# A change to a kernel

A Trainium2 kernel in raw Bass. Each change is traced through the code before it is run; then its result is given, and at the end why.

## The inputs

From the reference program:

~~~python
kernel_name = 'mk_decoder_preln_d2_seqx_r8_05be36'
~~~

The reference program's inputs, by name, type and shape:

~~~text
x: float32 [16, 64, 256]
ctx_1024: float32 [16, 64, 128]
mask_BxS2_bf1: bool [16, 64]
L0_attn_W_in: float32 [1280, 256]
L0_attn_W_dt: float32 [512, 128]
L0_attn_b_dt: float32 [512]
L0_attn_conv_w: float32 [512, 1, 4]
L0_attn_conv_b: float32 [512]
L0_attn_A_log: float32 [512, 16]
L0_attn_D_param: float32 [512]
L0_attn_W_out: float32 [256, 512]
L0_xattn_Wq: float32 [256, 2048]
L0_xattn_Wk: float32 [128, 2048]
L0_xattn_Wv: float32 [128, 2048]
L0_xattn_Wo: float32 [2048, 256]
L0_xattn_gq: float32 [128]
L0_xattn_gk: float32 [128]
L0_ffn_w_router: float32 [2, 256]
L0_ffn_w_fc: float32 [2, 1024, 256]
L0_ffn_w_proj: float32 [2, 256, 1024]
L1_attn_Wqkv: float32 [768, 256]
L1_attn_b_qkv: float32 [768]
L1_attn_Wout: float32 [256, 256]
L1_attn_b_out: float32 [256]
L1_xattn_Wq: float32 [256, 2048]
L1_xattn_Wk: float32 [128, 1024]
L1_xattn_Wv: float32 [128, 1024]
L1_xattn_Wo: float32 [2048, 256]
L1_ffn_w_gate: float32 [1024, 256]
L1_ffn_w_up: float32 [1024, 256]
L1_ffn_w_down: float32 [256, 1024]
~~~

## The kernel

This version passes the check below. Parts that the changes do not touch are left out, as marked.

~~~python
from contextlib import ExitStack
import concourse.bass as bass
from concourse import mybir
F32 = mybir.dt.float32
BF16 = mybir.dt.bfloat16
U8 = mybir.dt.uint8
ALU = mybir.AluOpType
ACT = mybir.ActivationFunctionType
AX = mybir.AxisListType
B, S, D = 16, 64, 256
TOK = B * S
NT = TOK // 128
KH = D // 128
HALF = TOK // 2
EPS = 1e-5
DI, DXB, DST, DCONV, DTR = 512, 64, 16, 4, 128
NK = DI // 128
CD, HD, NH = 128, 128, 16
NKV = 8
HID = 1024
HB = HID // 128
HDS = D // NH
M_X, M_B, M_C, M_DT = DI, 2 * DI, 2 * DI + DXB, 3 * DI + DXB
M_COLS = M_DT + DTR
MAGIC = 1.5 * 2.0 ** 23
NEG = -1e30
QSCALE = float(HD) ** -0.5
LOG1P_SPLIT = 2.0 ** -8
class Counted:
    def __init__(self, sem):
        self.sem, self.n = sem, 0
# ... lines 32 to 41 left out
def program(nc, io, out):
    ctx = ExitStack()
    with ctx:
        def sb(name, shape, dt=F32):
            return ctx.enter_context(nc.sbuf_tensor(name, shape, dt))
        sems = {}
        def sem(name):
            if name not in sems:
                sems[name] = ctx.enter_context(nc.semaphore(name))
            return sems[name]
        ident = sb("ident", [128, 128])
        identb = sb("identb", [128, 128], BF16)
        ones = sb("ones", [128, 128])
        sel_b = sb("sel_b", [96, 32, 128], BF16)
        sel_c = sb("sel_c", [96, 4, 128], BF16)
# ... lines 57 to 66 left out
        a_log = sb("a_log", [128, NK, DST])
        mpar = sb("mpar", [128, NK, 8])
        qkb = sb("qkb", [128, 4])
        ps = ctx.enter_context(nc.psum_tensor("ps", [128, 8, 512], F32))
        region = {"A": sb("region_a", [128, 48 * 256]), "B": sb("region_b", [128, 48 * 256]),
                  "C": sb("region_c", [128, 64 * 256])}
        def view(name, kb, shape, dt=F32, rows=128):
            size = 4 if dt == F32 else 2 if dt == BF16 else 1
            n = 1
            for d in shape:
                n *= d
            a = int(kb * 256)
            words = n * size // 4
            v = region[name][0:rows, a:a + words]
            if dt != F32:
                v = v.bitcast(dt)
            if len(shape) == 2:
                v = v.rearrange("p (a b) -> p a b", b=shape[1])
            if len(shape) == 3:
                v = v.rearrange("p (a b c) -> p a b c", b=shape[1], c=shape[2])
            return v
        eps_col = small[:, 0:1]
        one_col = small[:, 1:2]
        gq_col, gk_col, g_col = small[:, 3:4], small[:, 4:5], small[:, 5:6]
        m_win = view("B", 0, [KH, M_COLS])
        m_wdt = view("B", 14, [DI])
        m_wout = view("B", 16, [NK, D])
        m_sb = view("B", 20, [2, TOK], BF16, 96)
        m_sc = view("B", 24, [4, TOK], BF16, 96)
        m_part = [view("B", 32 + 2 * i, [TOK], BF16) for i in range(3)]
        m_rest = view("B", 38, [TOK])
        m_dtl = view("B", 42, [TOK])
        m_da = [view("C", 4 * i, [B, S]) for i in range(2)]
        m_dbu = [view("C", 8 + 4 * i, [TOK]) for i in range(2)]
        m_h = [view("C", 16 + 4 * i, [TOK]) for i in range(2)]
        m_hc = [view("C", 24 + 4 * i, [TOK]) for i in range(2)]
        m_u = view("C", 32, [TOK])
        m_delta = view("C", 36, [B, S])
        m_du = view("C", 40, [TOK])
        m_zs = view("C", 44, [TOK])
        m_yg = view("C", 48, [NK, TOK])
        wq = view("A", 0, [KH, NH * HD])
        wk = view("A", 16, [NH * HD])
        wvT = view("A", 24, [NH, CD])
# ... lines 111 to 162 left out
        t_r = view("C", 40, [HID])
        def tiles2(a):
            return ps[:, a, :].rearrange("p (t n) -> p t n", t=2)
        def pair(a):
            return ps[:, a:a + 2, :].rearrange("p a n -> p (a n)")
        def spread(col8):
            return col8.unsqueeze(2).to_broadcast([128, NT, S])
        def head_order(layer):
            order = [(("wvo", i, 0), "dve") for i in range(NH // 2)]
            if layer == 1:
                order += [(("wqk", i, 0), "act") for i in range(NH // 2)]
            for i in range(NH // 2 + 1):
                if i < NH // 2:
                    for a in range(2):
                        order += [(("q", 2 * i + a, c), "act") for c in range(2)]
                        if layer == 0:
                            order += [(("k", 2 * i + a, c), "act") for c in range(2)]
                            order += [(("ss", 2 * i + a, c), "act") for c in range(2)]
                            order += [(("qn", 2 * i + a, 0), "act")]
                if i >= 1:
                    order += [(("pT", i - 1, a), "dve") for a in range(2)]
                    order += [(("o", i - 1, n), "act") for n in range(4)]
            return order
        TURNS = [work_turns(head_order(0)), work_turns(head_order(1))]
        block = ctx.enter_context(nc.Block())
        @block.sync
        def _(sp):
            def load(dst, src, name):
                sp.dma_start(dst, src).then_inc(sem(name), 16)
            for g in range(4):
                load(x[:, 2 * g:2 * g + 2, :], io["x"][:, 2 * g:2 * g + 2, :], f"ld_rows{g}")
# ... lines 194 to 201 left out
            load(m_wout, io["m_wout"], "ld_m")
            load(wvT, io["x0_wvT"], "ld_x0")
            load(wo, io["x0_wo"], "ld_x0")
            load(wq, io["x0_wq"], "ld_x0")
            load(wk, io["x0_wk"], "ld_x0")
            load(ctxT[:, :], io["ctxT"], "ld_x0")
            load(ctxn[:, :, :], io["ctxn"], "ld_x0")
            for k in range(-1, NK):
                sp.wait_ge(sem("m_parts"), k + 2)
                if k < 0:
                    for part in range(3):
                        for a in range(2):
                            load(m_sb[32 * part:32 * part + 32, a, :], m_part[part][32 * a:32 * a + 32, :], "ld_sb")
                    sp.wait_ge(sem("ld_sb"), 96)
                else:
                    if k > 0:
                        sp.wait_ge(sem("m_c"), DST * k)
                    for part in range(3):
                        for a in range(4):
                            load(m_sc[32 * part:32 * part + 32, a, :], m_part[part][32 * a:32 * a + 32, :], "ld_sc")
            sp.wait_ge(sem("ln_xn"), 2 * NT)
            for name, dst in (("f_router", f_router), ("f_fc", f_fc), ("f_proj", f_proj)):
                load(dst, io[name], "ld_f")
            load(a_wqkv, io["a_wqkv"], "ld_a")
            load(a_wout, io["a_wout"], "ld_a")
            sp.wait_ge(sem("ln_xn"), 3 * NT)
            load(a_bias, io["a_bias"], "ld_a")
            load(a_bv, io["a_bv"].partition_broadcast(128), "ld_a")
            load(a_bo, io["a_bo"].partition_broadcast(128), "ld_a")
            for name, dst in (("x1_wvT", wvT1), ("x1_wo", wo1), ("x1_wqT", wqT1), ("x1_wkT", wkT1)):
                load(dst, io[name], "ld_x1")
            sp.wait_ge(sem("ln_xn"), 4 * NT)
            for i, name in enumerate(("t_gate", "t_up", "t_down")):
                load(t_w[i], io[name], "ld_t")
            sp.wait_ge(sem("ln_xn"), 5 * NT)
            load(mask_u8, io["mask"].partition_broadcast(128), "ld_x1m")
            for t in range(NT):
                sp.wait_ge(sem("y_done"), t + 1)
                sp.dma_start(out[:, t, :], x[:, t, :]).then_inc(sem("st_out"), 16)
            sp.wait_ge(sem("st_out"), 16 * NT)
        @block.gpsimd
        def _(pool):
# ... lines 244 to 251 left out
            for i in range(3):
# ... lines 253 to 255 left out
                pool.wait_ge(step.sem, step.n)
                pool.tensor_scalar(t_wq[i], t_w[i], MAGIC, None, ALU.subtract).then_inc(sem("t_wq"), 1)
        @block.scalar
        def _(act):
            step = Counted(sem("act_step"))
            def after(ins):
                step.on(ins)
                act.wait_ge(step.sem, step.n)
            def norm_rows(ln, transposed=True):
                for g in range(4):
                    act.wait_ge(sem("ln_var"), 4 * ln + g + 1)
                    r = rstd[:, 2 * g:2 * g + 2]
                    after(act.activation(r, mv[:, 2 * g:2 * g + 2, 1], ACT.Ln, bias=eps_col))
                    act.activation(r, r, ACT.Exp, scale=-0.5).then_inc(sem("ln_rstd"), 1)
                if transposed:
                    for g in range(4):
                        act.wait_ge(sem("ln_tr"), 4 * ln + g + 1)
                        act.activation(xnT[:, :, 256 * g:256 * g + 256], tiles2(g), ACT.Copy)\
                            .then_inc(sem("ln_T"), 1)
            def exp_tables():
                act.preload_act_table_set("natural_log_exp_and_others")
            exp_tables()
            act.wait_ge(sem("ready"), 1)
            norm_rows(0)
            act.wait_ge(sem("ld_const"), 160)
            act.activation(a_log[:, :, :], a_log[:, :, :], ACT.Exp).then_inc(sem("m_aexp"), 1)
            def split(bank, rows):
                p0, p1 = m_part[0][0:rows], m_part[1][0:rows]
                act.activation(p0, pair(bank)[0:rows], ACT.Copy).then_inc(sem("m_p0"), 1)
            for k in range(NK):
                base = 6 + 4 * (k - 1) if k else 0
                if k == 0:
                    act.wait_ge(sem("m_proj"), 1)
                    act.activation(m_dtl, pair(0), ACT.Copy).then_inc(sem("m_dtl"), 1)
                    act.wait_ge(sem("m_proj"), 2)
                    split(2, 64)
                    act.wait_ge(sem("m_r1"), 1)
                    act.activation(m_part[1][0:64], m_rest[0:64], ACT.Copy).then_inc(sem("m_p1"), 1)
                    base = 2
                    act.wait_ge(sem("ld_sb"), 96)
                else:
                    act.wait_ge(sem("ld_sc"), 192 * k)
                act.wait_ge(sem("m_proj"), base + 1)
                split(4, 128)
                act.wait_ge(sem("m_r1"), k + 2)
                act.activation(m_part[1], m_rest, ACT.Copy).then_inc(sem("m_p1"), 1)
                act.wait_ge(sem("m_proj"), base + 3)
                act.activation(m_zs, pair(2), ACT.Silu).then_inc(sem("m_zs"), 1)
                act.wait_ge(sem("m_conv"), k + 1)
                act.activation(m_u, m_h[0], ACT.Silu, bias=mpar[:, k, 4:5]).then_inc(sem("m_u"), 1)
                exp_tables()
                act.wait_ge(sem("m_proj"), base + 4)
                act.wait_ge(sem("m_b2"), 1)
                act.activation(m_dbu[0], pair(4), ACT.Identity, bias=mpar[:, k, 7:8]).then_inc(sem("m_dtx"), 1)
                after(act.activation(m_dbu[1], pair(4), ACT.Abs, bias=mpar[:, k, 7:8]))
                after(act.activation(m_hc[0], m_dbu[1], ACT.Exp, scale=-1.0))
                act.activation(m_hc[1], m_hc[0], ACT.Ln, bias=one_col).then_inc(sem("m_ln"), 1)
                act.wait_ge(sem("m_delta"), k + 1)
                for n in range(DST):
                    u = DST * k + n
                    if u >= 2:
                        act.wait_ge(sem("m_scan"), u - 1)
                    act.activation(m_da[n % 2][:, :, 1:S], m_delta[:, :, 1:S], ACT.Exp,
                                   scale=a_log[:, k, n:n + 1]).then_inc(sem("m_da"), 1)
            def cross(layer):
                turns, tag = TURNS[layer], f"x{layer}"
                filled, freed = sem(tag + "_filled"), sem(tag + "_free_act")
                def bank(job):
                    w = turns[job][0]
                    act.wait_ge(filled, w + 1)
                    return ps[:, 6 + w % 2, :]
                if layer == 1:
                    for i in range(NH // 2):
                        b = bank(("wqk", i, 0))
                        act.activation(wqk[:, 2 * i:2 * i + 2].rearrange("p a b c -> p (a b c)"), b,
                                       ACT.Copy).then_inc(freed, 1)
                def exps(i):
                    act.wait_ge(sem(tag + "_shift"), i + 1)
                    act.activation(sm_e, sm_t, ACT.Exp).then_inc(sem(tag + "_exp"), 1)
                def queries(h):
                    for c in range(2):
                        b = bank(("q", h, c))
                        if layer == 0:
                            act.activation(q_sq[:, c * HALF:c * HALF + HALF], b, ACT.Square)
                            a = h % 2 * TOK + c * HALF
                            act.activation(q_T[:, a:a + HALF], b, ACT.Copy).then_inc(freed, 1)
                        else:
                            dst = q_T.rearrange("p (b a q) -> p b a q", a=2, q=S)[:, 8 * c:8 * c + 8, h % 2, :]
                            act.activation(dst, b.rearrange("p (b q) -> p b q", q=S), ACT.Copy).then_inc(freed, 1)
                def keys(h):
                    if h >= 1:
# ... lines 347 to 421 left out
            for t in range(NT + 1):
# ... lines 423 to 429 left out
                if t >= 1:
                    act.wait_ge(sem("t_htr"), t)
                    act.activation(t_hqT, ps[:, 4, :].bitcast(BF16).rearrange("p (k n) -> p k n", k=HB),
                                   ACT.Copy).then_inc(sem("t_hT"), 1)
        @block.tensor
        def _(pe):
            def norm_rows(ln):
                for g in range(4):
                    pe.wait_ge(sem("ln_xn"), 8 * ln + 2 * g + 2)
                    for k in range(KH):
                        for a in range(2):
                            last = pe.transpose(tiles2(g)[:, k, 128 * a:128 * a + 128],
                                                xn[:, 2 * g + a, 128 * k:128 * k + 128], ident[:, :])
                    last.then_inc(sem("ln_tr"), 1)
                pe.wait_ge(sem("ln_T"), 4 * ln + 4)
            pe.wait_ge(sem("ld_const"), 160)
            norm_rows(0)
            pe.wait_ge(sem("ld_m"), 64)
            def project(bank, lhs, rows=128, rhs=None, halves=KH):
                for c in range(2):
                    for k in range(halves):
                        last = pe.matmul(ps[0:rows, bank + c, :], lhs(k),
                                         (rhs if rhs is not None else xnT[:, k, :])[:, c * HALF:c * HALF + HALF],
                                         start=(k == 0), stop=(k == halves - 1))
                last.then_inc(sem("m_proj"), 1)
            for kk in range(NK):
                if kk == 0:
                    project(0, lambda k: m_win[:, k, M_DT:M_COLS])
                    project(2, lambda k: m_win[:, k, M_B:M_C], 64)
                else:
                    pe.wait_ge(sem("m_scan"), DST * kk)
                    pe.wait_ge(sem("m_hc"), DST * kk)
                project(4, lambda k: m_win[:, k, M_C + 128 * kk:M_C + 128 * kk + 128])
                if kk == 0:
                    pe.wait_ge(sem("m_dtl"), 1)
                project(0, lambda k: m_win[:, k, M_X + 128 * kk:M_X + 128 * kk + 128])
                pe.wait_ge(sem("m_r1"), 1)
                project(2, lambda k: m_win[:, k, 128 * kk:128 * kk + 128])
                pe.wait_ge(sem("m_r1"), kk + 2)
                project(4, lambda k: m_wdt[:, 128 * kk:128 * kk + 128], 128, m_dtl, 1)
                pe.wait_ge(sem("ld_sb"), 96)
                pe.wait_ge(sem("ld_sc"), 192 * (kk + 1))
                def put_b(n):
                    u = DST * kk + n
                    if n >= 2:
                        pe.wait_ge(sem("m_dbu"), u - 1)
                    r = u % 32
                    for c in range(2):
                        last = pe.matmul(ps[:, 2 * (n % 2) + c, :], sel_b[:, r, :],
                                         m_sb[:, u // 32, c * HALF:c * HALF + HALF], start=True, stop=True)
                    last.then_inc(sem("m_b"), 1)
                pe.wait_ge(sem("m_conv"), kk + 1)
                pe.wait_ge(sem("m_zs"), kk + 1)
                put_b(0)
                pe.wait_ge(sem("m_ln"), kk + 1)
                for n in range(DST + 1):
                    u = DST * kk + n
                    if n + 1 < DST:
                        put_b(n + 1)
                    if n < DST:
                        if n >= 1:
                            pe.wait_ge(sem("m_hc"), u)
                        for c in range(2):
                            last = pe.matmul(ps[:, 4 + c, :], sel_c[:, n % 4, :],
                                             m_sc[:, n // 4, c * HALF:c * HALF + HALF], start=True, stop=True)
                        last.then_inc(sem("m_c"), 1)
                    if n >= 1:
                        pe.wait_ge(sem("m_hc"), u)
                        if n == 1 and kk >= 1:
                            pe.wait_ge(sem("m_yd"), kk)
                        for c in range(2):
                            last = pe.matmul(ps[:, 6 + c, :], ident[:, :],
                                             m_hc[(n - 1) % 2][:, c * HALF:c * HALF + HALF],
                                             start=(n == 1), stop=(n == DST))
                        last.then_inc(sem("m_y"), 1)
            pe.wait_ge(sem("m_yg"), NK)
            for t in range(NT):
                for k in range(NK):
                    last = pe.matmul(tiles2(t // 2)[:, t % 2, :], m_yg[:, k, 128 * t:128 * t + 128], m_wout[:, k, :],
                                     start=(k == 0), stop=(k == NK - 1))
                last.then_inc(sem("m_out"), 1)
            def cross(layer):
                turns, tag = TURNS[layer], f"x{layer}"
                by_turn = {w: (by, n) for w, by, n in turns.values()}
                pe.wait_ge(sem("ld_" + tag), 96 if layer == 0 else 64)
                def bank(job):
                    w = turns[job][0]
                    if w >= 2:
# ... lines 518 to 772 left out
        def _(dve):
            step = Counted(sem("dve_step"))
            def after(ins):
                step.on(ins)
                dve.wait_ge(step.sem, step.n)
            def norm_rows(ln, ready=None):
                def scale(g):
                    dve.wait_ge(sem("ln_rstd"), 4 * ln + g + 1)
                    for t in (2 * g, 2 * g + 1):
                        dve.tensor_scalar(xn[:, t, :], x[:, t, :], mv[:, t, 0:1], rstd[:, t:t + 1],
                                          ALU.subtract, ALU.mult).then_inc(sem("ln_xn"), 1)
                for g in range(4):
                    if ln == 0:
                        dve.wait_ge(sem(f"ld_rows{g}"), 16)
                    if ready is not None:
                        dve.wait_ge(ready[0], ready[1][g])
                        after(dve.tensor_tensor(x[:, 2 * g:2 * g + 2, :], tiles2(g), x[:, 2 * g:2 * g + 2, :],
                                                ALU.add))
                    for t in (2 * g, 2 * g + 1):
                        last = dve.bn_stats(stats[:, t, :], x[:, t, :])
                    after(last)
                    for t in (2 * g, 2 * g + 1):
                        last = dve.bn_aggr(mv[:, t, :], stats[:, t, :])
                    last.then_inc(sem("ln_var"), 1)
                    if g >= 1:
                        scale(g - 1)
                scale(3)
            dve.memset(eps_col, EPS)
            dve.memset(one_col, 1.0).then_inc(sem("ready"), 1)
            norm_rows(0)
            for i in range(2):
                after(dve.memset(m_da[i][:, :, 0:1], 0.0))
            dve.wait_ge(sem("ld_const"), 160)
            dve.tensor_scalar(mpar[:, :, 7:8], mpar[:, :, 6:7], 2.0, None, ALU.mult).then_inc(sem("m_b2"), 1)
            dve.wait_ge(sem("m_aexp"), 1)
            after(dve.tensor_scalar(a_log[:, :, :], a_log[:, :, :], -1.0, None, ALU.mult))
            def split(bank, rows, count):
                rest = m_rest[0:rows]
                dve.wait_ge(sem("m_p0"), count)
                dve.tensor_tensor(rest, pair(bank)[0:rows], m_part[0][0:rows], ALU.subtract)\
                    .then_inc(sem("m_r1"), 1)
                dve.wait_ge(sem("m_p1"), count)
                dve.tensor_tensor(m_part[2][0:rows], rest, m_part[1][0:rows], ALU.subtract)\
                    .then_inc(sem("m_parts"), 1)
            for k in range(NK):
                base = 2 if k == 0 else 6 + 4 * (k - 1)
                if k == 0:
                    split(2, 64, 1)
                    dve.wait_ge(sem("ld_sb"), 96)
                else:
                    dve.wait_ge(sem("ld_sc"), 192 * k)
                split(4, 128, k + 2)
                dve.wait_ge(sem("m_proj"), base + 2)
                raw = pair(0).rearrange("p (b t) -> p b t", t=S)
                acc = m_h[0].rearrange("p (b t) -> p b t", t=S)
                after(dve.tensor_scalar(m_h[0], pair(0), mpar[:, k, DCONV - 1:DCONV], None, ALU.mult))
                for lag in range(1, DCONV):
                    ins = dve.scalar_tensor_tensor(out=acc[:, :, lag:], in0=raw[:, :, :S - lag],
                                                   scalar=mpar[:, k, DCONV - 1 - lag:DCONV - lag],
                                                   in1=acc[:, :, lag:], op0=ALU.mult, op1=ALU.add)
                    if lag < DCONV - 1:
                        after(ins)
                ins.then_inc(sem("m_conv"), 1)
                dve.wait_ge(sem("m_ln"), k + 1)
                e, ln1 = m_hc[0], m_hc[1]
                after(dve.tensor_scalar(m_h[1], e, 1.0 / 3.0, -0.5, ALU.mult, ALU.add))
                after(dve.tensor_tensor(m_h[1], m_h[1], e, ALU.mult))
                after(dve.scalar_tensor_tensor(out=m_h[1], in0=m_h[1], scalar=1.0, in1=e, op0=ALU.add, op1=ALU.mult))
                dve.wait_ge(sem("m_u"), k + 1)
                after(dve.tensor_scalar(m_dbu[1], e, LOG1P_SPLIT, None, ALU.is_lt))
                after(dve.copy_predicated(ln1, m_dbu[1].bitcast(mybir.dt.uint32), m_h[1]))
                after(dve.scalar_tensor_tensor(out=m_delta.rearrange("p b t -> p (b t)"), in0=m_dbu[0], scalar=0.0,
                                               in1=ln1, op0=ALU.max, op1=ALU.add))
                dve.tensor_tensor(m_du, m_delta.rearrange("p b t -> p (b t)"), m_u, ALU.mult)\
                    .then_inc(sem("m_delta"), 1)
                dve.wait_ge(sem("m_delta"), k + 1)
                for n in range(DST):
                    u = DST * k + n
                    dve.wait_ge(sem("m_b"), u + 1)
                    dve.tensor_tensor(m_dbu[n % 2], pair(2 * (n % 2)), m_du, ALU.mult).then_inc(sem("m_dbu"), 1)
                    dve.wait_ge(sem("m_dbu"), u + 1)
                    dve.wait_ge(sem("m_da"), u + 1)
                    dve.tensor_tensor_scan(m_h[n % 2], m_da[n % 2].rearrange("p b t -> p (b t)"), m_dbu[n % 2], 0.0,
                                           ALU.mult, ALU.add).then_inc(sem("m_scan"), 1)
                    dve.wait_ge(sem("m_scan"), u + 1)
                    dve.wait_ge(sem("m_c"), u + 1)
                    if u >= 2:
                        dve.wait_ge(sem("m_y"), u - 1)
                    dve.tensor_tensor(m_hc[n % 2], pair(4), m_h[n % 2], ALU.mult).then_inc(sem("m_hc"), 1)
                dve.wait_ge(sem("m_y"), DST * (k + 1))
                dve.scalar_tensor_tensor(out=m_yg[:, k, :], in0=m_u, scalar=mpar[:, k, 5:6], in1=pair(6),
                                         op0=ALU.mult, op1=ALU.add).then_inc(sem("m_yd"), 1)
                dve.wait_ge(sem("m_yd"), k + 1)
                dve.wait_ge(sem("m_zs"), k + 1)
                dve.tensor_tensor(m_yg[:, k, :], m_yg[:, k, :], m_zs, ALU.mult).then_inc(sem("m_yg"), 1)
            def cross(layer):
                turns, tag = TURNS[layer], f"x{layer}"
                filled, freed = sem(tag + "_filled"), sem(tag + "_free_dve")
                def bank(job):
                    w = turns[job][0]
                    dve.wait_ge(filled, w + 1)
                    return ps[:, 6 + w % 2, :]
                for i in range(NH // 2):
                    b = bank(("wvo", i, 0))
                    dve.tensor_copy(wvo[:, 2 * i:2 * i + 2, :], b.rearrange("p (a n) -> p a n", a=2)).then_inc(freed, 1)
                top, den = small[:, 128:144], small[:, 144:160]
                def over_keys(col16):
                    return col16.unsqueeze(2).to_broadcast([128, B, S])
                def shift(i):
                    s = pair(4).rearrange("p (a b) -> p a b", b=S)
                    dve.wait_ge(sem(tag + "_s"), i + 1)
                    if layer == 0:
                        dve.wait_ge(sem("x0_rq"), 2 * i + 2)
                        ins = dve.tensor_tensor(sm_t, s, over_keys(small[:, 112:128]), ALU.mult)
                    else:
                        ins = dve.scalar_tensor_tensor(out=sm_t, in0=s, scalar=QSCALE, in1=mask_add,
                                                       op0=ALU.mult, op1=ALU.add)
                    ins.then_inc(sem(tag + "_t"), 1)
                    dve.wait_ge(sem(tag + "_t"), i + 1)
                    after(dve.tensor_reduce(top, sm_t, AX.X, ALU.max))
                    dve.tensor_tensor(sm_t, sm_t, over_keys(top), ALU.subtract).then_inc(sem(tag + "_shift"), 1)
                def divide(i):
                    dve.wait_ge(sem(tag + "_exp"), i + 1)
                    if layer == 1:
                        after(dve.tensor_tensor(sm_e, sm_e, mask_f, ALU.mult))
                    after(dve.tensor_reduce(den, sm_e, AX.X, ALU.add))
                    if layer == 1:
                        after(dve.tensor_scalar(den, den, 1e-30, None, ALU.max))
                    after(dve.reciprocal(den, den))
                    dve.tensor_tensor(sm_t, sm_e, over_keys(den), ALU.mult).then_inc(sem(tag + "_p"), 1)
                for i in range(NH // 2 + 1):
                    if i >= 1:
                        shift(i - 1)
                        divide(i - 1)
                    if i < NH // 2 and layer == 0:
                        for a in range(2):
                            for c in range(2):
                                cs = slice(c * HALF, c * HALF + HALF)
                                dve.wait_ge(sem("x0_rk"), 2 * (2 * i + a) + c + 1)
                                dve.tensor_tensor(k_T[a][:, cs], k_gain[:, cs], k_rn[:, cs], ALU.mult)\
                                    .then_inc(sem("x0_kT"), 1)
                    if i >= 1:
                        for a in range(2):
                            dve.tensor_copy(p_T[:, a, :], bank(("pT", i - 1, a))).then_inc(freed, 1)
# ... lines 917 to 1048 left out
    def kparts(a):
        return a.reshape(-1, 128, a.shape[1]).transpose(1, 0, 2)
# ... lines 1051 to 1061 left out
    mpar = np.concatenate([i["L0_attn_conv_w"].reshape(DI, DCONV), i["L0_attn_conv_b"][:, None],
                           i["L0_attn_D_param"][:, None], i["L0_attn_b_dt"][:, None], zero], axis=1)
# ... lines 1064 to 1066 left out
    sel_b = np.repeat((row == np.arange(32)[None, :])[:, :, None], 128, axis=2)
    sel_c = row[:, :, None] == 4 * (np.arange(128)[None, None, :] // 16) + np.arange(4)[None, :, None]
# ... lines 1069 to 1100 left out
def kernel(**inputs):
# ... lines 1102 to 1105 left out
    arrays, io = {}, {}
    for name, a in layouts({k: np.asarray(v) for k, v in inputs.items()}).items():
        arrays[f"in_{name}"] = a
        io[name] = nc.dram_tensor(f"in_{name}", a.shape, mybir.dt.from_np(a.dtype), kind="ExternalInput").ap()
    out = nc.dram_tensor("out_x", (128, NT, D), F32, kind="ExternalOutput").ap()
# ... lines 1111 to 1114 left out
~~~

## The check

Each version is built for the chip and then run in the instruction-level simulator with its race detector on. The run must end, and the outputs must be finite and agree with the reference within bounds. A version can fail by a data race, a semaphore race, a deadlock, NaN or inf, wrong values, a read of memory that it has not written, or a refusal by the build. The simulator fills memory that was never written with NaN and refuses most reads of bytes that still belong to an earlier tile.

## Change 1, to the kernel above

~~~diff
--- before.py
+++ after.py
@@ -92,19 +92,17 @@
         m_wdt = view("B", 14, [DI])
         m_wout = view("B", 16, [NK, D])
         m_sb = view("B", 20, [2, TOK], BF16, 96)
-        m_sc = view("B", 24, [4, TOK], BF16, 96)
-        m_part = [view("B", 32 + 2 * i, [TOK], BF16) for i in range(3)]
-        m_rest = view("B", 38, [TOK])
-        m_dtl = view("B", 42, [TOK])
+        m_sc = [view("B", 24 + 8 * i, [4, TOK], BF16, 96) for i in range(2)]
+        m_part = [view("B", 40 + 2 * i, [TOK], BF16) for i in range(3)]
+        m_rest, m_dtl, m_e, m_ln, m_dtx, m_acc = [view("A", 4 * i, [TOK]) for i in range(6)]
         m_da = [view("C", 4 * i, [B, S]) for i in range(2)]
         m_dbu = [view("C", 8 + 4 * i, [TOK]) for i in range(2)]
         m_h = [view("C", 16 + 4 * i, [TOK]) for i in range(2)]
         m_hc = [view("C", 24 + 4 * i, [TOK]) for i in range(2)]
-        m_u = view("C", 32, [TOK])
-        m_delta = view("C", 36, [B, S])
-        m_du = view("C", 40, [TOK])
-        m_zs = view("C", 44, [TOK])
-        m_yg = view("C", 48, [NK, TOK])
+        m_u = view("C", 32, [NK, TOK])
+        m_delta = [view("C", 48 + 4 * i, [B, S]) for i in range(2)]
+        m_du = view("C", 56, [TOK])
+        m_zs = view("C", 60, [TOK])
         wq = view("A", 0, [KH, NH * HD])
         wk = view("A", 16, [NH * HD])
         wvT = view("A", 24, [NH, CD])
@@ -167,6 +165,19 @@
             return ps[:, a:a + 2, :].rearrange("p a n -> p (a n)")
         def spread(col8):
             return col8.unsqueeze(2).to_broadcast([128, NT, S])
+        def proj_no(what, k):
+            if what == "low rank":
+                return 1
+            if what == "B":
+                return 2
+            if k == 0 and what != "z":
+                return {"u": 3, "C": 4, "dt": 5}[what]
+            if what == "z":
+                return 9 + 4 * k if k < NK - 1 else 6 + 4 * k
+            return 5 + 4 * (k - 1) + {"dt": 1, "u": 2, "C": 3}[what]
+        PROJ_PAIR = {"u": 4, "C": 6, "dt": 0}
+        def proj_pair(what, k):
+            return PROJ_PAIR[what] if k == 0 and what != "z" else 6
         def head_order(layer):
             order = [(("wvo", i, 0), "dve") for i in range(NH // 2)]
             if layer == 1:
@@ -202,8 +213,6 @@
             load(m_wout, io["m_wout"], "ld_m")
             load(wvT, io["x0_wvT"], "ld_x0")
             load(wo, io["x0_wo"], "ld_x0")
-            load(wq, io["x0_wq"], "ld_x0")
-            load(wk, io["x0_wk"], "ld_x0")
             load(ctxT[:, :], io["ctxT"], "ld_x0")
             load(ctxn[:, :, :], io["ctxn"], "ld_x0")
             for k in range(-1, NK):
@@ -214,11 +223,15 @@
                             load(m_sb[32 * part:32 * part + 32, a, :], m_part[part][32 * a:32 * a + 32, :], "ld_sb")
                     sp.wait_ge(sem("ld_sb"), 96)
                 else:
-                    if k > 0:
-                        sp.wait_ge(sem("m_c"), DST * k)
+                    if k >= 2:
+                        sp.wait_ge(sem("m_hc"), DST * (k - 1))
                     for part in range(3):
                         for a in range(4):
-                            load(m_sc[32 * part:32 * part + 32, a, :], m_part[part][32 * a:32 * a + 32, :], "ld_sc")
+                            load(m_sc[k % 2][32 * part:32 * part + 32, a, :], m_part[part][32 * a:32 * a + 32, :], "ld_sc")
+            sp.wait_ge(sem("m_delta"), NK)
+            sp.wait_ge(sem("m_u"), NK)
+            load(wq, io["x0_wq"], "ld_x0")
+            load(wk, io["x0_wk"], "ld_x0")
             sp.wait_ge(sem("ln_xn"), 2 * NT)
             for name, dst in (("f_router", f_router), ("f_fc", f_fc), ("f_proj", f_proj)):
                 load(dst, io[name], "ld_f")
@@ -279,44 +292,68 @@
             norm_rows(0)
             act.wait_ge(sem("ld_const"), 160)
             act.activation(a_log[:, :, :], a_log[:, :, :], ACT.Exp).then_inc(sem("m_aexp"), 1)
-            def split(bank, rows):
-                p0, p1 = m_part[0][0:rows], m_part[1][0:rows]
-                act.activation(p0, pair(bank)[0:rows], ACT.Copy).then_inc(sem("m_p0"), 1)
-            for k in range(NK):
-                base = 6 + 4 * (k - 1) if k else 0
+            def done(what, k):
+                act.wait_ge(sem("m_proj"), proj_no(what, k))
+                return pair(proj_pair(what, k))
+            def part0(src, rows, count):
+                if count == 1:
+                    act.wait_ge(sem("ld_sb"), 96)
+                if count >= 2:
+                    act.wait_ge(sem("ld_sc"), 192 * (count - 1))
+                act.activation(m_part[0][0:rows], src[0:rows], ACT.Copy).then_inc(sem("m_p0"), 1)
+            def part1(rows, count):
+                act.wait_ge(sem("m_r1"), count + 1)
+                act.activation(m_part[1][0:rows], m_rest[0:rows], ACT.Copy).then_inc(sem("m_p1"), 1)
+            def step_in(k):
+                src = done("dt", k)
                 if k == 0:
-                    act.wait_ge(sem("m_proj"), 1)
-                    act.activation(m_dtl, pair(0), ACT.Copy).then_inc(sem("m_dtl"), 1)
-                    act.wait_ge(sem("m_proj"), 2)
-                    split(2, 64)
-                    act.wait_ge(sem("m_r1"), 1)
-                    act.activation(m_part[1][0:64], m_rest[0:64], ACT.Copy).then_inc(sem("m_p1"), 1)
-                    base = 2
-                    act.wait_ge(sem("ld_sb"), 96)
+                    act.wait_ge(sem("m_b2"), 1)
                 else:
-                    act.wait_ge(sem("ld_sc"), 192 * k)
-                act.wait_ge(sem("m_proj"), base + 1)
-                split(4, 128)
-                act.wait_ge(sem("m_r1"), k + 2)
-                act.activation(m_part[1], m_rest, ACT.Copy).then_inc(sem("m_p1"), 1)
-                act.wait_ge(sem("m_proj"), base + 3)
-                act.activation(m_zs, pair(2), ACT.Silu).then_inc(sem("m_zs"), 1)
+                    act.wait_ge(sem("m_delta"), k)
+                act.activation(m_dtx, src, ACT.Identity, bias=mpar[:, k, 7:8])
+                act.activation(m_e, src, ACT.Abs, bias=mpar[:, k, 7:8]).then_inc(sem("m_ax"), 1)
+            def step_log(k):
+                act.wait_ge(sem("m_ax"), k + 1)
+                after(act.activation(m_e, m_e, ACT.Exp, scale=-1.0))
+                act.activation(m_ln, m_e, ACT.Ln, bias=one_col).then_inc(sem("m_ln"), 1)
+            def channels(k):
                 act.wait_ge(sem("m_conv"), k + 1)
-                act.activation(m_u, m_h[0], ACT.Silu, bias=mpar[:, k, 4:5]).then_inc(sem("m_u"), 1)
-                exp_tables()
-                act.wait_ge(sem("m_proj"), base + 4)
-                act.wait_ge(sem("m_b2"), 1)
-                act.activation(m_dbu[0], pair(4), ACT.Identity, bias=mpar[:, k, 7:8]).then_inc(sem("m_dtx"), 1)
-                after(act.activation(m_dbu[1], pair(4), ACT.Abs, bias=mpar[:, k, 7:8]))
-                after(act.activation(m_hc[0], m_dbu[1], ACT.Exp, scale=-1.0))
-                act.activation(m_hc[1], m_hc[0], ACT.Ln, bias=one_col).then_inc(sem("m_ln"), 1)
-                act.wait_ge(sem("m_delta"), k + 1)
-                for n in range(DST):
-                    u = DST * k + n
-                    if u >= 2:
-                        act.wait_ge(sem("m_scan"), u - 1)
-                    act.activation(m_da[n % 2][:, :, 1:S], m_delta[:, :, 1:S], ACT.Exp,
-                                   scale=a_log[:, k, n:n + 1]).then_inc(sem("m_da"), 1)
+                act.activation(m_u[:, k, :], m_acc, ACT.Silu, bias=mpar[:, k, 4:5]).then_inc(sem("m_u"), 1)
+            act.wait_ge(sem("m_proj"), 1)
+            act.activation(m_dtl, pair(0), ACT.Copy).then_inc(sem("m_dtl"), 1)
+            act.wait_ge(sem("m_proj"), 2)
+            part0(pair(2), 64, 0)
+            part1(64, 0)
+            part0(done("C", 0), 128, 1)
+            part1(128, 1)
+            step_in(0)
+            step_log(0)
+            channels(0)
+            exp_tables()
+            for u in range(NK * DST):
+                k, n = u // DST, u % DST
+                if n == 0:
+                    act.wait_ge(sem("m_delta"), k + 1)
+                if u >= 2:
+                    act.wait_ge(sem("m_scan"), u - 1)
+                act.activation(m_da[n % 2][:, :, 1:S], m_delta[k % 2][:, :, 1:S], ACT.Exp,
+                               scale=a_log[:, k, n:n + 1]).then_inc(sem("m_da"), 1)
+                if k < NK - 1:
+                    if n == 2:
+                        step_in(k + 1)
+                    if n == 3:
+                        step_log(k + 1)
+                    if n == 10:
+                        part0(done("C", k + 1), 128, k + 2)
+                    if n == 12:
+                        part1(128, k + 2)
+                    if n == DST - 1:
+                        channels(k + 1)
+                if n == DST - 1:
+                    z = done("z", k)
+                    act.wait_ge(sem("m_yg"), k)
+                    act.activation(m_zs, z, ACT.Silu).then_inc(sem("m_zs"), 1)
+                    exp_tables()
             def cross(layer):
                 turns, tag = TURNS[layer], f"x{layer}"
                 filled, freed = sem(tag + "_filled"), sem(tag + "_free_act")
@@ -445,67 +482,90 @@
             pe.wait_ge(sem("ld_const"), 160)
             norm_rows(0)
             pe.wait_ge(sem("ld_m"), 64)
-            def project(bank, lhs, rows=128, rhs=None, halves=KH):
-                for c in range(2):
+            def project(pair_at, lhs, rows=128, rhs=None, halves=KH, cs=(0, 1)):
+                for c in cs:
                     for k in range(halves):
-                        last = pe.matmul(ps[0:rows, bank + c, :], lhs(k),
+                        last = pe.matmul(ps[0:rows, pair_at + c, :], lhs(k),
                                          (rhs if rhs is not None else xnT[:, k, :])[:, c * HALF:c * HALF + HALF],
                                          start=(k == 0), stop=(k == halves - 1))
-                last.then_inc(sem("m_proj"), 1)
-            for kk in range(NK):
-                if kk == 0:
-                    project(0, lambda k: m_win[:, k, M_DT:M_COLS])
-                    project(2, lambda k: m_win[:, k, M_B:M_C], 64)
+                if cs[-1] == 1:
+                    last.then_inc(sem("m_proj"), 1)
+            def steps(k):
+                project(proj_pair("dt", k), lambda _: m_wdt[:, 128 * k:128 * k + 128], 128, m_dtl, 1)
+            def columns(what, k, cs=(0, 1)):
+                a = {"u": M_X, "C": M_C, "z": 0}[what] + 128 * k
+                project(proj_pair(what, k), lambda kh: m_win[:, kh, a:a + 128], cs=cs)
+            project(0, lambda k: m_win[:, k, M_DT:M_COLS])
+            project(2, lambda k: m_win[:, k, M_B:M_C], 64)
+            columns("u", 0)
+            columns("C", 0)
+            pe.wait_ge(sem("m_dtl"), 1)
+            steps(0)
+            def put_b(u):
+                if u == 0:
+                    pe.wait_ge(sem("m_ax"), 1)
+                    pe.wait_ge(sem("ld_sb"), 96)
                 else:
-                    pe.wait_ge(sem("m_scan"), DST * kk)
-                    pe.wait_ge(sem("m_hc"), DST * kk)
-                project(4, lambda k: m_win[:, k, M_C + 128 * kk:M_C + 128 * kk + 128])
-                if kk == 0:
-                    pe.wait_ge(sem("m_dtl"), 1)
-                project(0, lambda k: m_win[:, k, M_X + 128 * kk:M_X + 128 * kk + 128])
-                pe.wait_ge(sem("m_r1"), 1)
-                project(2, lambda k: m_win[:, k, 128 * kk:128 * kk + 128])
-                pe.wait_ge(sem("m_r1"), kk + 2)
-                project(4, lambda k: m_wdt[:, 128 * kk:128 * kk + 128], 128, m_dtl, 1)
-                pe.wait_ge(sem("ld_sb"), 96)
-                pe.wait_ge(sem("ld_sc"), 192 * (kk + 1))
-                def put_b(n):
-                    u = DST * kk + n
-                    if n >= 2:
-                        pe.wait_ge(sem("m_dbu"), u - 1)
-                    r = u % 32
-                    for c in range(2):
-                        last = pe.matmul(ps[:, 2 * (n % 2) + c, :], sel_b[:, r, :],
-                                         m_sb[:, u // 32, c * HALF:c * HALF + HALF], start=True, stop=True)
-                    last.then_inc(sem("m_b"), 1)
-                pe.wait_ge(sem("m_conv"), kk + 1)
-                pe.wait_ge(sem("m_zs"), kk + 1)
-                put_b(0)
-                pe.wait_ge(sem("m_ln"), kk + 1)
-                for n in range(DST + 1):
-                    u = DST * kk + n
-                    if n + 1 < DST:
-                        put_b(n + 1)
-                    if n < DST:
-                        if n >= 1:
-                            pe.wait_ge(sem("m_hc"), u)
-                        for c in range(2):
-                            last = pe.matmul(ps[:, 4 + c, :], sel_c[:, n % 4, :],
-                                             m_sc[:, n // 4, c * HALF:c * HALF + HALF], start=True, stop=True)
-                        last.then_inc(sem("m_c"), 1)
-                    if n >= 1:
-                        pe.wait_ge(sem("m_hc"), u)
-                        if n == 1 and kk >= 1:
-                            pe.wait_ge(sem("m_yd"), kk)
-                        for c in range(2):
-                            last = pe.matmul(ps[:, 6 + c, :], ident[:, :],
-                                             m_hc[(n - 1) % 2][:, c * HALF:c * HALF + HALF],
-                                             start=(n == 1), stop=(n == DST))
-                        last.then_inc(sem("m_y"), 1)
+                    pe.wait_ge(sem("m_dbu"), u)
+                for c in range(2):
+                    last = pe.matmul(ps[:, c, :], sel_b[:, u % 32, :], m_sb[:, u // 32, c * HALF:c * HALF + HALF],
+                                     start=True, stop=True)
+                last.then_inc(sem("m_b"), 1)
+            def put_c(u):
+                k, n = u // DST, u % DST
+                if u == 0:
+                    pe.wait_ge(sem("m_r1"), 1)
+                else:
+                    pe.wait_ge(sem("m_hc"), u)
+                if n == 0:
+                    pe.wait_ge(sem("ld_sc"), 192 * (k + 1))
+                for c in range(2):
+                    last = pe.matmul(ps[:, 2 + c, :], sel_c[:, n % 4, :],
+                                     m_sc[k % 2][:, n // 4, c * HALF:c * HALF + HALF], start=True, stop=True)
+                last.then_inc(sem("m_c"), 1)
+            def add_state(u):
+                k, n = u // DST, u % DST
+                pe.wait_ge(sem("m_hc"), u + 1)
+                if u == 0:
+                    pe.wait_ge(sem("m_conv"), 1)
+                elif n == 0:
+                    pe.wait_ge(sem("m_yd"), k)
+                for c in range(2):
+                    last = pe.matmul(ps[:, 4 + c, :], ident[:, :], m_hc[n % 2][:, c * HALF:c * HALF + HALF],
+                                     start=(n == 0), stop=(n == DST - 1))
+                last.then_inc(sem("m_y"), 1)
+            put_b(0)
+            for u in range(NK * DST):
+                k, n = u // DST, u % DST
+                put_c(u)
+                if u >= 1:
+                    add_state(u - 1)
+                if u + 1 < NK * DST:
+                    put_b(u + 1)
+                if k < NK - 1:
+                    if n == 1:
+                        if k == 0:
+                            pe.wait_ge(sem("m_r1"), 2)
+                        else:
+                            pe.wait_ge(sem("m_zs"), k)
+                        steps(k + 1)
+                    if n in (3, 4):
+                        pe.wait_ge(sem("m_ax"), k + 2)
+                        columns("u", k + 1, (n - 3,))
+                    if n in (7, 9):
+                        pe.wait_ge(sem("m_conv"), k + 2)
+                        columns("C", k + 1, ((n - 7) // 2,))
+                if n in (12, 14):
+                    if k < NK - 1:
+                        pe.wait_ge(sem("m_r1"), k + 3)
+                    else:
+                        pe.wait_ge(sem("m_zs"), k)
+                    columns("z", k, ((n - 12) // 2,))
+            add_state(NK * DST - 1)
             pe.wait_ge(sem("m_yg"), NK)
             for t in range(NT):
                 for k in range(NK):
-                    last = pe.matmul(tiles2(t // 2)[:, t % 2, :], m_yg[:, k, 128 * t:128 * t + 128], m_wout[:, k, :],
+                    last = pe.matmul(tiles2(t // 2)[:, t % 2, :], m_u[:, k, 128 * t:128 * t + 128], m_wout[:, k, :],
                                      start=(k == 0), stop=(k == NK - 1))
                 last.then_inc(sem("m_out"), 1)
             def cross(layer):
@@ -806,26 +866,25 @@
             dve.tensor_scalar(mpar[:, :, 7:8], mpar[:, :, 6:7], 2.0, None, ALU.mult).then_inc(sem("m_b2"), 1)
             dve.wait_ge(sem("m_aexp"), 1)
             after(dve.tensor_scalar(a_log[:, :, :], a_log[:, :, :], -1.0, None, ALU.mult))
-            def split(bank, rows, count):
-                rest = m_rest[0:rows]
-                dve.wait_ge(sem("m_p0"), count)
-                dve.tensor_tensor(rest, pair(bank)[0:rows], m_part[0][0:rows], ALU.subtract)\
+            def done(what, k):
+                dve.wait_ge(sem("m_proj"), proj_no(what, k))
+                return pair(proj_pair(what, k))
+            def rest_of(src, rows, count):
+                dve.wait_ge(sem("m_p0"), count + 1)
+                dve.tensor_tensor(m_rest[0:rows], src[0:rows], m_part[0][0:rows], ALU.subtract)\
                     .then_inc(sem("m_r1"), 1)
-                dve.wait_ge(sem("m_p1"), count)
-                dve.tensor_tensor(m_part[2][0:rows], rest, m_part[1][0:rows], ALU.subtract)\
+            def last_part(rows, count):
+                dve.wait_ge(sem("m_r1"), count + 1)
+                dve.wait_ge(sem("m_p1"), count + 1)
+                dve.tensor_tensor(m_part[2][0:rows], m_rest[0:rows], m_part[1][0:rows], ALU.subtract)\
                     .then_inc(sem("m_parts"), 1)
-            for k in range(NK):
-                base = 2 if k == 0 else 6 + 4 * (k - 1)
-                if k == 0:
-                    split(2, 64, 1)
-                    dve.wait_ge(sem("ld_sb"), 96)
-                else:
-                    dve.wait_ge(sem("ld_sc"), 192 * k)
-                split(4, 128, k + 2)
-                dve.wait_ge(sem("m_proj"), base + 2)
-                raw = pair(0).rearrange("p (b t) -> p b t", t=S)
-                acc = m_h[0].rearrange("p (b t) -> p b t", t=S)
-                after(dve.tensor_scalar(m_h[0], pair(0), mpar[:, k, DCONV - 1:DCONV], None, ALU.mult))
+            def convolve(k):
+                src = done("u", k)
+                raw = src.rearrange("p (b t) -> p b t", t=S)
+                acc = m_acc.rearrange("p (b t) -> p b t", t=S)
+                if k:
+                    dve.wait_ge(sem("m_u"), k)
+                after(dve.tensor_scalar(m_acc, src, mpar[:, k, DCONV - 1:DCONV], None, ALU.mult))
                 for lag in range(1, DCONV):
                     ins = dve.scalar_tensor_tensor(out=acc[:, :, lag:], in0=raw[:, :, :S - lag],
                                                    scalar=mpar[:, k, DCONV - 1 - lag:DCONV - lag],
@@ -833,38 +892,64 @@
                     if lag < DCONV - 1:
                         after(ins)
                 ins.then_inc(sem("m_conv"), 1)
+            def softplus(k):
                 dve.wait_ge(sem("m_ln"), k + 1)
-                e, ln1 = m_hc[0], m_hc[1]
-                after(dve.tensor_scalar(m_h[1], e, 1.0 / 3.0, -0.5, ALU.mult, ALU.add))
-                after(dve.tensor_tensor(m_h[1], m_h[1], e, ALU.mult))
-                after(dve.scalar_tensor_tensor(out=m_h[1], in0=m_h[1], scalar=1.0, in1=e, op0=ALU.add, op1=ALU.mult))
-                dve.wait_ge(sem("m_u"), k + 1)
-                after(dve.tensor_scalar(m_dbu[1], e, LOG1P_SPLIT, None, ALU.is_lt))
-                after(dve.copy_predicated(ln1, m_dbu[1].bitcast(mybir.dt.uint32), m_h[1]))
-                after(dve.scalar_tensor_tensor(out=m_delta.rearrange("p b t -> p (b t)"), in0=m_dbu[0], scalar=0.0,
-                                               in1=ln1, op0=ALU.max, op1=ALU.add))
-                dve.tensor_tensor(m_du, m_delta.rearrange("p b t -> p (b t)"), m_u, ALU.mult)\
-                    .then_inc(sem("m_delta"), 1)
-                dve.wait_ge(sem("m_delta"), k + 1)
-                for n in range(DST):
-                    u = DST * k + n
-                    dve.wait_ge(sem("m_b"), u + 1)
-                    dve.tensor_tensor(m_dbu[n % 2], pair(2 * (n % 2)), m_du, ALU.mult).then_inc(sem("m_dbu"), 1)
-                    dve.wait_ge(sem("m_dbu"), u + 1)
-                    dve.wait_ge(sem("m_da"), u + 1)
-                    dve.tensor_tensor_scan(m_h[n % 2], m_da[n % 2].rearrange("p b t -> p (b t)"), m_dbu[n % 2], 0.0,
-                                           ALU.mult, ALU.add).then_inc(sem("m_scan"), 1)
-                    dve.wait_ge(sem("m_scan"), u + 1)
-                    dve.wait_ge(sem("m_c"), u + 1)
-                    if u >= 2:
-                        dve.wait_ge(sem("m_y"), u - 1)
-                    dve.tensor_tensor(m_hc[n % 2], pair(4), m_h[n % 2], ALU.mult).then_inc(sem("m_hc"), 1)
+                poly, below = m_dbu_spare(k), m_rest
+                after(dve.tensor_scalar(poly, m_e, 1.0 / 3.0, -0.5, ALU.mult, ALU.add))
+                after(dve.tensor_tensor(poly, poly, m_e, ALU.mult))
+                after(dve.scalar_tensor_tensor(out=poly, in0=poly, scalar=1.0, in1=m_e, op0=ALU.add, op1=ALU.mult))
+                dve.wait_ge(sem("m_p1"), k + 1)
+                after(dve.tensor_scalar(below, m_e, LOG1P_SPLIT, None, ALU.is_lt))
+                after(dve.copy_predicated(m_ln, below.bitcast(mybir.dt.uint32), poly))
+                if k >= 2:
+                    dve.wait_ge(sem("m_da"), DST * (k - 1))
+                dve.scalar_tensor_tensor(out=m_delta[k % 2].rearrange("p b t -> p (b t)"), in0=m_dtx, scalar=0.0,
+                                         in1=m_ln, op0=ALU.max, op1=ALU.add).then_inc(sem("m_delta"), 1)
+            def m_dbu_spare(k):
+                return m_u[:, k, :]
+            def finish_block(k):
                 dve.wait_ge(sem("m_y"), DST * (k + 1))
-                dve.scalar_tensor_tensor(out=m_yg[:, k, :], in0=m_u, scalar=mpar[:, k, 5:6], in1=pair(6),
+                dve.scalar_tensor_tensor(out=m_u[:, k, :], in0=m_u[:, k, :], scalar=mpar[:, k, 5:6], in1=pair(4),
                                          op0=ALU.mult, op1=ALU.add).then_inc(sem("m_yd"), 1)
                 dve.wait_ge(sem("m_yd"), k + 1)
                 dve.wait_ge(sem("m_zs"), k + 1)
-                dve.tensor_tensor(m_yg[:, k, :], m_yg[:, k, :], m_zs, ALU.mult).then_inc(sem("m_yg"), 1)
+                dve.tensor_tensor(m_u[:, k, :], m_u[:, k, :], m_zs, ALU.mult).then_inc(sem("m_yg"), 1)
+            rest_of(pair(2), 64, 0)
+            last_part(64, 0)
+            convolve(0)
+            rest_of(done("C", 0), 128, 1)
+            last_part(128, 1)
+            softplus(0)
+            for u in range(NK * DST):
+                k, n = u // DST, u % DST
+                if n == 0:
+                    dve.wait_ge(sem("m_u"), k + 1)
+                    dve.wait_ge(sem("m_delta"), k + 1)
+                    after(dve.tensor_tensor(m_du, m_delta[k % 2].rearrange("p b t -> p (b t)"), m_u[:, k, :],
+                                            ALU.mult))
+                dve.wait_ge(sem("m_b"), u + 1)
+                dve.tensor_tensor(m_dbu[n % 2], pair(0), m_du, ALU.mult).then_inc(sem("m_dbu"), 1)
+                dve.wait_ge(sem("m_dbu"), u + 1)
+                dve.wait_ge(sem("m_da"), u + 1)
+                dve.tensor_tensor_scan(m_h[n % 2], m_da[n % 2].rearrange("p b t -> p (b t)"), m_dbu[n % 2], 0.0,
+                                       ALU.mult, ALU.add).then_inc(sem("m_scan"), 1)
+                if n == 0 and k:
+                    finish_block(k - 1)
+                dve.wait_ge(sem("m_scan"), u + 1)
+                dve.wait_ge(sem("m_c"), u + 1)
+                if u >= 2:
+                    dve.wait_ge(sem("m_y"), u - 1)
+                dve.tensor_tensor(m_hc[n % 2], pair(2), m_h[n % 2], ALU.mult).then_inc(sem("m_hc"), 1)
+                if k < NK - 1:
+                    if n == 5:
+                        convolve(k + 1)
+                    if n == 7:
+                        softplus(k + 1)
+                    if n == 11:
+                        rest_of(done("C", k + 1), 128, k + 2)
+                    if n == 13:
+                        last_part(128, k + 2)
+            finish_block(NK - 1)
             def cross(layer):
                 turns, tag = TURNS[layer], f"x{layer}"
                 filled, freed = sem(tag + "_filled"), sem(tag + "_free_dve")
~~~

### Trace

1. The hunks, in order.
- Views: `m_sc` becomes two buffers (B 24 and 32); `m_part` moves to B 40..46; `m_rest, m_dtl, m_e, m_ln, m_dtx, m_acc` take A 0..24; `m_u` is now [NK, TOK] at C 32..48; `m_delta` is doubled at C 48..56; `m_du` at C 56, `m_zs` at C 60; `m_yg` is gone.
- Helpers: `proj_no`, `proj_pair` give `m_proj` counts and PSUM pairs.
- Sync: `wq`, `wk` load after `m_delta` and `m_u` reach NK; the `m_sc` reload waits on `m_hc`.
- Scalar: a prologue, then one loop over u = 0..63 with `step_in`, `step_log`, `part0`, `part1`, `channels` spliced in.
- Tensor: `put_b` in pair 0, `put_c` in pair 2, state sum in pair 4, later projections in pair 6.
- Vector: `rest_of`, `last_part`, `convolve`, `softplus`, `finish_block` in one loop.

2. Space. Region B: 24 + 8 + 8 = 40, parts end at 46 of 48 KiB. Region A: six views end at 24, where `wvT` starts. Region C: 32 + 16 = 48, then 56, 60, 64 of 64. All fit, without overlap inside the mamba stage.

3. `m_proj` counts. Issue on PE: low rank 1, B 2, u0 3, C0 4, dt0 5. Then in block 0: dt1 at n = 1 is 6, u1 is 7 (the increment only when `cs[-1] == 1`), C1 8, z0 9. `proj_no("dt", 1)` = 6, u 7, C 8, z0 = 9. Block 1: 10, 11, 12, z1 = 13 = 9 + 4. Block 2 ends at z2 = 17. Block 3 has z only: 18 = 6 + 12. The counts agree.

4. PSUM pairs 0 and 2. Does `steps(0)` overwrite the low-rank result early? PE waits `m_dtl` 1 first. `put_b(0)` waits `m_ax` 1, which follows both scalar reads of pair 0 on that queue. `put_b(u)` waits `m_dbu` u, so the vector read of u-1 is complete. `put_c(0)` waits `m_r1` 1, which itself follows `m_p0`; later ones wait `m_hc` u. These two pairs are ordered.

5. PSUM pairs 4 and 6. `add_state(0)` waits `m_conv` 1 for u0; `add_state(16)` waits `m_yd` 1. In pair 6: dt1 waits `m_r1` 2 (C0 read), u1 waits `m_ax` 2, C1 waits `m_conv` 2, z0 waits `m_r1` 3, dt2 waits `m_zs` 1. Each wait names the last reader of the preceding content.

6. Deadlock, block 0. `step_in(1)` on the scalar queue at n = 2 needs `m_proj` 6, issued by PE at n = 1 after `put_b(2)`, needing `m_dbu` 2. The vector queue reaches that with `m_da` 1, already issued. `convolve(1)` at n = 5 needs u1, issued at PE n = 4. `rest_of` at n = 11 needs `part0` at scalar n = 10, which needs C1 from PE n = 9. `finish_block(0)` at u = 16 needs `m_y` 16: PE runs `add_state(15)` after `put_c(16)`, which waits only `m_hc` 16. Its `m_zs` 1 comes from scalar u = 15. No cycle appears; the last trips only drop the next-block jobs.

7. `m_sc` reuse. The load for k = 2 waits `m_hc` 16, so every `put_c` of block 0 has been consumed. `ld_sc` rises by 3 × 4 × 16 = 192 per block, matching `192 * (k + 1)`. That reload is safe.

8. `wq` over `m_rest`, `wk` over `m_acc`. Sync has already waited `m_parts` 5 before, so the last `m_rest` read is finished; `m_delta` 4 covers `m_e`, `m_ln`, `m_dtx`, and `m_u` 4 covers `m_acc`. `m_dtl` was last read by dt3, which precedes `m_ax` 4. Nothing of the old contents is still needed.

9. The scratch in `softplus`: `poly, below = m_dbu_spare(k), m_rest`, and `m_dbu_spare` returns `m_u[:, k, :]`. The same bytes are written by `channels(k)` on the scalar engine. What orders the two? For k + 1 = 1: `softplus(1)` runs at vector n = 7, `channels(1)` at scalar u = 15, after `act.wait_ge(sem("m_scan"), u - 1)` = 14, i.e. scan 13, issued after the softplus on the vector queue. Ordered, and the Silu result lands last. Blocks 2 and 3 behave alike.

10. Block 0 is different, because both sit in the prologue. Scalar order: `step_in(0)`, `step_log(0)` (ending with `.then_inc(sem("m_ln"), 1)`), `channels(0)`. `channels(0)` waits only `act.wait_ge(sem("m_conv"), 1)`. Vector order: `convolve(0)`, which gives `m_conv` 1, then `rest_of`, `last_part`, `softplus(0)`. So `m_conv` 1 is raised before `softplus(0)` begins, and places no bound on its end.

11. Is there an order the other way? `softplus(0)` waits `m_ln` 1 and `m_p1` 1; both are raised by scalar instructions in front of the Silu, not by the Silu itself. `m_u` is awaited by vector only at u = 0, after `softplus(0)` has written and read `poly`. The first scalar wait on `m_delta` comes in the loop, after `channels(0)`. Nothing, in either direction, orders the write `act.activation(m_u[:, k, :], m_acc, ACT.Silu, ...)` against `dve.tensor_scalar(poly, m_e, ...)`, the two following writes and the read in `copy_predicated`. The Trainium skill's overview says that engines run in parallel and meet only through semaphores, and calls unsynchronised access to the same memory a real hazard.

12. In time they coincide: `m_ln` 1 releases the vector engine just as the scalar queue moves on to its Silu, `m_conv` 1 being already met because C0's vector work came after it. The mixed contents would also make `m_du` wrong for block 0, but the unordered access is met first. The old code kept its polynomial in `m_h[1]`, apart from the `m_u` buffer.

13. Remaining places. `below` on `m_rest` in `softplus(0)`: the wait on `m_p1` 1 is weak, but `last_part(128, 1)` on the same queue already waited `m_p1` 2, so `part1` has read it. `m_delta[k % 2]` for k = 2 waits `m_da` 16. `m_zs` waits `m_yg` k. `m_dtx` and `m_e` are rewritten only after `m_delta` k. No other fault found there.

14. Weighing. Counts, banks and waits hold everywhere except block 0's use of `m_u[:, 0, :]` as polynomial scratch while `channels(0)` writes it. The missing order exists on every schedule and arises early in the mamba stage, before any value reaches an output. The forecast is a data race between scalar and vector engines in SBUF.

Verdict before the run: it fails with a data race (chance of passing: 4 in 100).

### Result

The version failed with a data race.

~~~text
RaceCondition: Single-core race (core 0)
WRITE(region_c) without proper synchronization with prior op WRITE(region_c) which is Activation instruction #23, but this WRITE is only synchronized with Activation instructions through #22.
Prior Instruction I-291 : ACT Activation wait:S[m_conv]>=1 out=[dt.float32@region_c_set+8192:[[16384, 128], [1, 1024]]] in=[dt.float32@region_a_set+5120:[[12288, 128], [1, 1024]], dt.float32@mpar_set+4:[[32, 128], [1, 1]], 1, 0] func=ActivationFunctionType.Silu  update:S[m_u]++1
Current Instruction I-5515 : DVE TensorScalarPtr wait:S[m_ln]>=1 out=[dt.float32@region_c_set+8192:[[16384, 128], [1, 1024]]] in=[dt.float32@region_a_set+2048:[[12288, 128], [1, 1024]], 0.3333333333333333, -0.5] op0=AluOpType.mult reverse0=False op1=AluOpType.add reverse1=False apply_transpose=False is_tensor_scalar_addr=False is_scalar_tensor_tensor=False is_tensor_tensor_scan=False negate_second_output=False  update:S[dve_step]++1
~~~

## Trying a fix

Steps 9 to 11 found this fault. Prior I-291, Activation #23, is the Silu of `channels(0)` behind `m_conv` 1; I-5515 is the first `poly` write, whose `m_ln` 1 covers Activation only through #22. Both write `region_c` +8192, `m_u[:, 0, :]`. The Silu needs `m_delta` k + 1.

~~~diff
--- before.py
+++ after.py
@@ -319,4 +319,5 @@
             def channels(k):
                 act.wait_ge(sem("m_conv"), k + 1)
+                act.wait_ge(sem("m_delta"), k + 1)
                 act.activation(m_u[:, k, :], m_acc, ACT.Silu, bias=mpar[:, k, 4:5]).then_inc(sem("m_u"), 1)
             act.wait_ge(sem("m_proj"), 1)
~~~

`m_delta` k + 1 rises after `copy_predicated` has read `poly`, so the Silu lands last in every block. The new wait closes no cycle: `softplus(0)` needs `m_ln` 1, raised before `channels(0)`, and later softplus calls run at vector n = 7, ahead of scalar n = 15, with no need of that block's `m_u`. Counts and space stay as they were. A recount of the banks, `m_sc`, `m_e` and `m_zs` finds no second fault; left-out lines remain the main risk. Chance of passing: 88 in 100.

The patched version passed the check.

The run confirms that the `m_delta` wait removes the race and closes no cycle; the patched version was not run on a chip. The patch cures the fault, and keeps `m_u[:, k, :]` as scratch. It gives up the overlap of the Silu of `channels(0)` with `softplus(0)`. In later blocks the wait is already implied by the `m_scan` wait ahead of `channels(k + 1)`, so it costs no further order there.

## Why change 1 failed

The rule comes from the message: a write must be ordered, by a wait or a chain of waits, against the other engine's write to the same bytes. Before the change the polynomial lay in `m_h[1]`, which the Silu did not write.

A chip would be exposed too: the Trainium skill's overview calls unsynchronized access to the same memory a real hazard. Which write wins on a chip was not run.

The trace in hindsight. The forecast was right. Steps 10 and 11 decided it. Three side claims do not hold as written.

Step 6 says of `put_c(16)` "which waits only `m_hc` 16". At n = 0 it also waits `ld_sc` 192 * 2 = 384. Those loads follow `m_parts` 3, raised at vector n = 13, so no cycle results.

Step 6 also says that "the last trips only drop the next-block jobs". In block 3 the tensor engine also waits `m_zs` 3 before the z projection, in place of `m_r1`. The scalar engine raises it at u = 47, so no cycle results.

Step 11 says "`m_u` is awaited by vector only at u = 0". It is awaited at n = 0 of every block and in `convolve(k)` for k of 1 or more. The first such wait is still at u = 0, after `softplus(0)`, so the finding stands.

The first run stopped at this race; the pass of the patched version supports the bank, count and deadlock closures.

To carry over. When a reordered pipeline borrows a result buffer as scratch, check the prologue trip separately for a wait, or a chain of waits, that orders the scratch user against the engine that writes the result; loop trips may be ordered by waits that the prologue lacks.
